# A change to a kernel

A Trainium2 kernel in Tile. Each change is traced through the code before it is run; then its result is given, and at the end why.

## The inputs

From the reference program:

~~~python
kernel_name = 'mk_gps_d1_gnn_r8_cf39e1'
~~~

The reference program's inputs, by name, type and shape:

~~~text
x: float32 [12500, 256]
src: int32 [200000]
dst: int32 [200000]
edge_weight: float32 [200000]
L0_gnn_W: float32 [256, 256]
L0_gnn_b: float32 [256]
L0_mix_Wqkv: float32 [1536, 256]
L0_mix_Wout: float32 [256, 512]
L0_mix_bout: float32 [256]
L0_ffn_gate_w: float32 [256, 8]
L0_ffn_gate_b: float32 [8]
L0_ffn_w1: float32 [8, 256, 1024]
L0_ffn_b1: float32 [8, 1024]
L0_ffn_w2: float32 [8, 1024, 256]
L0_ffn_b2: float32 [8, 256]
~~~

## The kernel

This version passes the check below. Parts that the changes do not touch are left out, as marked.

~~~python
from contextlib import ExitStack
import concourse.bass as bass
import concourse.tile as tile
from concourse import mybir
from concourse.bass import ds
from concourse._compat import with_exitstack
F32 = mybir.dt.float32
F32R = mybir.dt.float32r
BF = mybir.dt.bfloat16
I32 = mybir.dt.int32
AF = mybir.ActivationFunctionType
OP = mybir.AluOpType
AX = mybir.AxisListType
PSUM = bass.MemoryType.PSUM
DRAM = bass.MemoryType.DRAM
Off = bass.IndirectOffsetOnAxis
N, D, NE = 12500, 256, 200000
# ... lines 18 to 24 stand in the diff
R = 128
NT = -(-N // R)
RL = N - (NT - 1) * R
NS = -(-NB // 4) * 4
EB = 125
EC = NE // EB
# ... lines 31 to 41 stand in the diff
JR = 256
NOJOB = E * ES
# ... lines 44 to 50 left out
def gps_layer(ctx: ExitStack, tc: tile.TileContext, x, src, dst, ew, gW, gb, Wqkv, Wout, bout,
              gate_w, gate_b, w1, b1, w2, b2, out):
    nc = tc.nc
    V, S, G, T, SY = nc.vector, nc.scalar, nc.gpsimd, nc.tensor, nc.sync
# ... lines 55 to 66 stand in the diff
    dif = cst.tile([128, 128], I32, name="dif")
    G.iota(dif, pattern=[[1, 128]], base=0, channel_multiplier=-1)
    ident = cst.tile([128, 128], F32, name="ident")
    V.tensor_scalar(ident, dif, 0.0, None, op0=OP.is_equal)
# ... lines 71 to 73 left out
    V.tensor_scalar(lows, dif, 0.0, None, op0=OP.is_gt)
    V.scalar_tensor_tensor(lows, identb, HOT, lows, op0=OP.mult, op1=OP.add)
    lowi = cst.tile([128, 128], BF, name="lowi")
    V.tensor_scalar(lowi, dif, 0.0, None, op0=OP.is_ge)
# ... lines 78 to 80 left out
    G.iota(iof, pattern=[[1, 128]], base=0, channel_multiplier=0, allow_small_or_imprecise_dtypes=True)
# ... lines 82 to 84 left out
    G.iota(ut_i, pattern=[[-1, CT], [1, CT + 1]], base=0, channel_multiplier=0)
    U = cst.tile([128, CT, CT + 1], BF, name="U")
    V.tensor_scalar(U, ut_i, 0.0, None, op0=OP.is_gt)
# ... lines 88 to 94 left out
    first = cst.tile([2, 1], F32, name="first")
# ... lines 96 to 105 left out
    def split(hi, lo, v):
        S.activation(hi, v, AF.Copy)
        V.tensor_tensor(lo, v, hi, op=OP.subtract)
    HL = ((0, 0), (0, 1), (1, 0))
    def mul3(p, lhs, rhs, first=True, last=True):
        for i, (h, k) in enumerate(HL):
            for c in range(2):
# ... lines 113 to 173 stand in the diff
    sbh = ep.tile([EB, EC], BF, name="sbh")
    wv = ep.tile([EB, EC], F32, name="wv")
    SY.dma_start(wv, ew.rearrange("(p c) -> p c", p=EB))
    with tc.tile_pool(name="ep0", bufs=1) as ep0:
# ... lines 178 to 185 left out
        V.tensor_scalar(sb, sb, MAGIC, None, op0=OP.add)
        V.tensor_scalar(sb, sb, MAGIC, None, op0=OP.subtract)
        V.tensor_copy(sbh, sb)
# ... lines 189 to 203 stand in the diff
    O, Of, cc, oi, cb, Rm = {}, {}, {}, {}, {}, {}
    def wide(a, n):
        return a.rearrange("p (g t) -> p g t", t=4)[:, :, None, :].to_broadcast([EB, 4, n, 4])
    def sort_one(c):
        cs = slice(c * CT, (c + 1) * CT)
        O[c] = so.tile([EB, 4, NS, 4], BF, name="O", bufs=5)
# ... lines 210 to 216 stand in the diff
        cc[c] = so.tile([NS, CT], BF, name="cc")
# ... lines 218 to 233 stand in the diff
            pc = sps.tile([EB, 4, NS], F32, name="pc")
            T.matmul(pc, lows[:EB, :EB], O[c][:, g].rearrange("p s t -> p t s"), start=True, stop=False)
# ... lines 236 to 249 left out
        R = so.tile([EB, 4, RC, 4], BF, name="R")
# ... lines 251 to 260 left out
    def sort_place(c):
        pm = sps.tile([NS, RC, 2], F32, name="pq")
        for t in range(CT):
            T.matmul(pm, Of[c][:, t // 4, t % 4, :], Rm[c][:, t // 4, t % 4], start=(t == 0), stop=(t == CT - 1))
        ms = so.tile([NS, RC, 2], F32, name="ms", bufs=3)
# ... lines 266 to 272 stand in the diff
        for i in range(NCH + 5):
            if 0 <= i - 5 < NCH:
                sort_store(i - 5, ms.pop(i - 5))
# ... lines 276 to 285 left out
            if i < NCH:
                pf[i] = sort_hot(i)
            if 0 <= i - 2 < NCH:
# ... lines 289 to 297 stand in the diff
                SY.dma_start(xg[g][:, :nb], x[g * R:(g + nb) * R].rearrange("(b p) d -> p b d", p=R))
                return
            V.memset(xg[g][:, nb - 1], 0.0)
# ... lines 301 to 310 stand in the diff
                V.bn_stats(st[:, b], xg[g][:, b])
            for b in range(nb):
# ... lines 313 to 368 stand in the diff
    aps = ctx.enter_context(tc.tile_pool(name="aps", bufs=1, space=PSUM))
    ml, gt, sel, acc, old = {}, {}, {}, {}, {}
    LEAD = 10
    now = dict(P=0.0, E=0.0, V=0.0, A=0.0)
    def spend(cost):
        for k, c in zip("EVA", cost):
            if c:
                now[k] = max(now[k], now["P"]) + c
    def fits(cost):
# ... lines 378 to 384 stand in the diff
                self.done = True
                return False
            if c is None:
                return False
# ... lines 389 to 442 stand in the diff
            select(k, i)
        for i in range(nt):
            q, r = divmod(i, GB * tb)
            if r == GB * tb // 2 and (q + 1) * GB < NB:
                lists(k, q + 1)
            if i + LEAD < nt:
# ... lines 449 to 474 stand in the diff
                sq[b] = at.tile([R, 16, DH], F32, name="sq")
            p = aps.tile([R, 512], F32, name="kvp", bufs=2)
            mul3(p, lambda h, c: xt[b][:, h, c, :], lambda h, c: WkvT[:, h, c, u * 512:(u + 1) * 512])
            S.activation(sq[b][:, u * 8:u * 8 + 8, :].rearrange("p a b -> p (a b)"), p, AF.Square)
            S.activation(kv[b][:, u], p, AF.Copy)
        def var(b):
            ss[b] = at.tile([R, 16], F32, name="ss")
            V.tensor_reduce(ss[b], sq.pop(b), axis=AX.X, op=OP.add)
            V.tensor_scalar(ss[b], ss[b], 1.0 / DH, EPS, op0=OP.mult, op1=OP.add)
            V.tensor_tensor(ss[b][:, :8], ss[b][:, :8], ss[b][:, 8:], op=OP.mult)
            S.activation(ss[b][:, :8], ss[b][:, :8], AF.Sqrt)
        def scale(b):
            s = ss.pop(b)
            V.reciprocal(s[:, :8], s[:, :8])
            v = kv[b][:, 1].rearrange("p (a b) -> p a b", a=8)
            V.tensor_tensor(v, v, s[:, :8, None].to_broadcast([R, 8, DH]), op=OP.mult)
        def dot(b, hh):
            for h in hh:
# ... lines 493 to 527 stand in the diff
            T.matmul(p, db[:, h, :], Wq[:, h, :], start=True, stop=True)
            S.activation(Tt[:, h, :], p, AF.Copy)
            yield (440, 0, 0)
        for c in range(2):
            p = aps.tile([128, D], F32, name="kvp", bufs=2)
            for h in range(4):
                T.matmul(p, Tt[:, h, c * 128:(c + 1) * 128], WoT[:, h, :], start=(h == 0), stop=(h == 3))
            split(Mw[:, 0, c, :], Mw[:, 1, c, :], p)
# ... lines 536 to 567 stand in the diff
    V.tensor_copy(bad, o2)
    ecst.close()
# ... lines 570 to 578 stand in the diff
                w_i = fb.tile([EB, 1], F32, name="w_i")
# ... lines 580 to 586 stand in the diff
                pe = fbp.tile([EB, EB], F32, name="pe")
                T.matmul(pe, s_f.to_broadcast([EB, EB]), ident[:EB, :EB], start=True, stop=True)
                eq = fb.tile([EB, EB], F32, name="eq")
                V.tensor_scalar(eq, pe, s_f, None, op0=OP.is_equal)
                pq = fbp.tile([EB, D], F32, name="pq")
                T.matmul(pq, eq, m, start=True, stop=True)
                low = fb.tile([EB, EB], F32, name="low")
# ... lines 594 to 596 left out
                V.tensor_reduce(du, low, axis=AX.X, op=OP.add)
                V.tensor_scalar(du, du, BIG, None, op0=OP.mult)
# ... lines 599 to 607 stand in the diff
    gwt = rp.tile([128, 2, E], F32, name="gwt", bufs=1)
    SY.dma_start(gwt, gate_w.rearrange("(a p) e -> p a e", p=128))
    gbt = rp.tile([128, E], F32, name="gbt", bufs=1)
# ... lines 611 to 615 left out
    base = rp.tile([128, E], F32, name="base", bufs=1)
    V.tensor_scalar(base, iof[:, :E], float(ES), -1.0, op0=OP.mult, op1=OP.add)
    tok = rp.tile([128, 1], F32, name="tok", bufs=1)
    G.iota(tok, pattern=[[1, 1]], base=1, channel_multiplier=1, allow_small_or_imprecise_dtypes=True)
    there = rp.tile([128, 1], F32, name="there", bufs=1)
    V.tensor_scalar(there, tok, float(RL), None, op0=OP.is_le)
    RG = 4
    NG = -(-NT // RG)
    A = {}
    snap = {}
    sent = [0]
    kept = [0]
# ... lines 628 to 630 left out
        return a[:R, None, :].to_broadcast([R, RG, E])
# ... lines 632 to 652 stand in the diff
        if j == 0:
            A["row", q] = rp.tile([R, RG, RW], F32, name="row", bufs=3)
            A["mv", q] = rp.tile([R, RG, 2], F32, name="rmv", bufs=3)
        row = A["row", q]
        V.tensor_tensor(row[:, j:j + 2, D:2 * D], A.pop(("py", i)), A.pop(("e", i)), op=OP.add)
        st = rp.tile([R, 2, 6], F32, name="rst")
        for b in range(2):
            V.bn_stats(st[:, b], row[:, j + b, D:2 * D])
        for b in range(2):
            V.bn_aggr(A["mv", q][:, j + b], st[:, b])
        if j + 2 == nr(q):
            n = nr(q)
            A["rs", q] = rp.tile([R, RG], F32, name="rrs")
            S.activation(A["rs", q][:, :n], A["mv", q][:, :n, 1], AF.Sqrt, bias=epsc[:R])
            if q == NG - 1:
                n -= 1
                SY.dma_start(out[(NT - 1) * R:], row[:RL, n, D:2 * D])
            SY.dma_start(out[q * RG * R:(q * RG + n) * R].rearrange("(b p) d -> p b d", p=R), row[:, :n, D:2 * D])
    def norm(q):
        rs, mv, row = A.pop(("rs", q)), A.pop(("mv", q)), A["row", q]
# ... lines 673 to 677 left out
    def turn(i):
        q, j = i // 2, i % 2 * 2
        p = A["pt", i] = cps.tile([128, 2, 2, R], F32, name="pl")
        for b in range(2):
            for c in range(2):
                T.transpose(p[:, b, c, :], A["row", q][:, j + b, c * 128:(c + 1) * 128], ident)
# ... lines 684 to 687 left out
        pl = A["pl", i] = cps.tile([R, 2, E], F32, name="pl")
# ... lines 689 to 702 left out
        V.tensor_reduce(mx, lg, axis=AX.X, op=OP.max)
        V.tensor_tensor(lg, lg, bc(mx), op=OP.subtract)
# ... lines 705 to 710 left out
        V.tensor_reduce(sm, lg, axis=AX.X, op=OP.add)
        V.reciprocal(sm, sm)
        V.tensor_tensor(lg, lg, bc(sm), op=OP.mult)
        V.tensor_reduce(pr, lg, axis=AX.X, op=OP.max)
        V.tensor_tensor(t3, lg, bc(pr), op=OP.is_equal)
        V.tensor_tensor(t3, t3, bce(rev), op=OP.mult)
        V.tensor_reduce(sm, t3, axis=AX.X, op=OP.max)
        oh = A["oh", q] = rp.tile([R, RG, E], F32, name="oh", bufs=3)
        V.tensor_tensor(oh, bce(rev), bc(sm), op=OP.is_equal)
# ... lines 720 to 740 left out
        V.tensor_tensor(t3, t3, oh, op=OP.mult)
        V.tensor_reduce(s, t3, axis=AX.X, op=OP.add)
        V.tensor_tensor(t3, oh, bce(lim), op=OP.mult)
        V.tensor_reduce(e_, t3, axis=AX.X, op=OP.add)
        V.tensor_tensor(e_, s, e_, op=OP.is_ge)
        si = A["si", q] = rp.tile([R, RG], I32, name="rsi", bufs=3)
        V.scalar_tensor_tensor(si, e_, BIG, s, op0=OP.mult, op1=OP.add)
# ... lines 748 to 751 left out
    def send(q, j):
        if not (0 <= q < NG and j < nr(q)):
            return
        G.indirect_dma_start(out=rb_d[:, :], out_offset=Off(ap=A["si", q][:, j:j + 1], axis=0),
                             in_=A["row", q][:, j], in_offset=None, bounds_check=NOJOB - 1, oob_is_err=False)
        now["P"] += 1045
        if j == nr(q) - 1:
            del A["si", q], A["row", q]
            sent[0] = q + 1
    def route_gen():
        npair = NT // 2
        def ready(i):
            return kept[0] * B >= min(N, 2 * (i + 1) * R) or kept[0] == NB
        for i in range(2):
            while not ready(i):
# ... lines 767 to 772 stand in the diff
                prev = 0 <= k < npair
                if i < npair:
                    if i + 2 < npair:
                        while not ready(i + 2):
# ... lines 777 to 792 stand in the diff
                send(q - 2, 2 * j + 1)
# ... lines 794 to 806 left out
    done = rp.tile([1, E], F32, name="done", bufs=1)
# ... lines 808 to 819 left out
        V.tensor_tensor(av, counts, est, op=OP.subtract)
        V.tensor_scalar(av, av, float(CAP), float(JR - 1) if last else 0.0, op0=OP.min, op1=OP.add)
        V.tensor_scalar(av, av, 1.0 / JR, -(JR - 1) / (2.0 * JR), op0=OP.mult, op1=OP.add)
        V.tensor_scalar(av, av, MAGIC, None, op0=OP.add)
        V.scalar_tensor_tensor(av, av, MAGIC, done, op0=OP.subtract, op1=OP.subtract)
        V.tensor_tensor(x3, incl, av[:, None, :].to_broadcast([1, E, E]), op=OP.mult)
        V.tensor_reduce(pr, x3, axis=AX.X, op=OP.add)
        jj = iof[:1, :W]
        V.tensor_tensor(cm, pr[:, None, :].to_broadcast([1, W, E]), jj[:, :, None].to_broadcast([1, W, E]), op=OP.is_le)
        V.tensor_reduce(ej, cm, axis=AX.X, op=OP.add)
        V.tensor_tensor(w3, cm, pr[:, None, :].to_broadcast([1, W, E]), op=OP.mult)
        V.tensor_reduce(tj, w3, axis=AX.X, op=OP.max)
        V.tensor_tensor(w3, ej[:, :, None].to_broadcast([1, W, E]), iof[:1, None, :E].to_broadcast([1, W, E]), op=OP.is_equal)
        V.tensor_tensor(w3, w3, done[:, None, :].to_broadcast([1, W, E]), op=OP.mult)
        V.tensor_reduce(dj, w3, axis=AX.X, op=OP.add)
        V.tensor_tensor(dj, dj, tj, op=OP.subtract)
        V.tensor_tensor(dj, dj, jj, op=OP.add)
        job = rp.tile([1, 2, W], I32, name="job", bufs=3)
        V.tensor_scalar(tj, ej, float(ES), None, op0=OP.mult)
        V.scalar_tensor_tensor(tj, dj, float(JR), tj, op0=OP.mult, op1=OP.add)
        V.tensor_scalar(job[:, 0], tj, float(NOJOB), None, op0=OP.min)
        V.tensor_scalar(job[:, 1], ej, float(E - 1), None, op0=OP.min)
        V.tensor_tensor(pr, pr, av, op=OP.subtract)
        V.tensor_scalar(pr, pr, -1.0, float(n), op0=OP.mult, op1=OP.add)
        V.tensor_scalar(pr, pr, 0.0, None, op0=OP.max)
        V.tensor_tensor(pr, pr, av, op=OP.min)
        V.tensor_tensor(done, done, pr, op=OP.add)
# ... lines 847 to 850 left out
    def job_load(n, job, k):
# ... lines 852 to 858 stand in the diff
        b2t = xp.tile([2, D], F32R, name="b2t", bufs=3)
        SY.dma_start(b2t.bitcast(F32), b2_d[ds(ev, 1)].rearrange("e h d -> (e h) d"))
        JB[n] = dict(rt=rt, ev=ev, b1=b1t, b2=b2t)
# ... lines 862 to 868 left out
    def w_part(n, k, p, lo):
        j = JB[n]
        if k == 1:
            if p == 0 and not lo:
                j["w1"] = fx["pool"].tile([128, 2, 2, F], F32R, name="w1h", bufs=1)
# ... lines 874 to 879 left out
    def half(lo, h, l, v):
        if lo:
            V.tensor_tensor(l, v, h, op=OP.subtract)
        else:
            S.activation(h, v, AF.Copy)
# ... lines 885 to 887 left out
        p = j["px"] = aps.tile([128, 2, 2, 128], F32, name="dots")
# ... lines 889 to 898 left out
        j["ph", p] = ph = aps.tile([128, 2, JR], F32, name="kvp", bufs=2)
# ... lines 900 to 914 left out
            j["py"] = aps.tile([128, 2, D], F32, name="acc")
# ... lines 916 to 927 left out
    def job_out(n, i):
        j = JB[n]
        xp = fx["pool"]
        y, rt = j["y"][:, i], j["rt"][:, i]
        if i == 0:
            j["u"] = xp.tile([128, 2, D], F32, name="u")
            j["tj"] = xp.tile([128, 2], I32, name="tj")
            ti = xp.tile([128, 2], F32, name="ti")
            V.tensor_scalar(ti, j["rt"][:, :, 2 * D + 1], 0.0, BIG, op0=OP.is_equal, op1=OP.mult)
# ... lines 937 to 945 stand in the diff
        V.tensor_tensor(u, u, rt[:, D:2 * D], op=OP.add)
    def job_put(n, i):
        j = JB[n]
        G.indirect_dma_start(out=out, out_offset=Off(ap=j["tj"][:, i:i + 1], axis=0), in_=j["u"][:, i], in_offset=None,
                             bounds_check=N - 1, oob_is_err=False)
# ... lines 951 to 953 left out
    def job_gen():
# ... lines 955 to 972 left out
        for t in range(-12, 8 * NJ + 20):
# ... lines 974 to 1002 left out
            m, r = divmod(t - 1, 8)
            if r < 4 and is_job(m):
# ... lines 1005 to 1011 stand in the diff
                w_load(m, 2, r)
            if r >= 4 and is_job(m + 1):
                while not load(m + 1):
# ... lines 1015 to 1018 left out
    def work(limit):
        n = 0
        while n < limit and fits((1, 1, 1)):
            n += 1
            if not ag.done:
                if ag.step():
                    continue
                if ag.done:
                    wcst.close()
                    fx["stack"] = ctx.enter_context(ExitStack())
                    fx["pool"] = fx["stack"].enter_context(tc.tile_pool(name="xp", bufs=2, side="right"))
                continue
            p = rg.step()
            if fits((1, 1, 1)):
# ... lines 1033 to 1042 stand in the diff
        work(4)
_INS = ["x", "src", "dst", "edge_weight", "L0_gnn_W", "L0_gnn_b", "L0_mix_Wqkv", "L0_mix_Wout", "L0_mix_bout",
# ... lines 1045 to 1060 left out
~~~

## The check

Each version is built for the chip and then run in the instruction-level simulator with its race detector on. The run must end, and the outputs must be finite and agree with the reference within bounds. A version can fail by a data race, a semaphore race, a deadlock, NaN or inf, wrong values, a read of memory that it has not written, or a refusal by the build. The simulator fills memory that was never written with NaN and refuses most reads of bytes that still belong to an earlier tile. Tile gives a tile its slot at its first write; tiles of one tag take their slots in the order in which the code first writes them, while other ready work may be reordered; a deadlock over slots is found when the kernel is built.

## Change 1, to the kernel above

~~~diff
--- before.py
+++ after.py
@@ -18,7 +18,7 @@
 H, DH = 8, 64
 E, F, CAP = 8, 1024, 1954
 EPS = 1e-5
-B = 118
+B = 115
 NB = -(-N // B)
 NL = N - (NB - 1) * B
 NP = NB * B
@@ -31,11 +31,11 @@
 CT = 16
 NCH = EC // CT
 RC = 48
-CH = (28, NCH - 28)
-TB = (5, 12)
-LCAP = tuple(t * 128 for t in TB)
-LROW = tuple(c + RC for c in LCAP)
-LRR = tuple(-(-NS * r // (64 * RC)) * 64 * RC for r in LROW)
+CH = (0, 16, 46, NCH)
+TB = (0, 2, 6, 16)
+LCAP = TB[-1] * 128
+LROW = LCAP + RC
+LRR = -(-NS * LROW // (64 * RC)) * 64 * RC
 GB = 12
 RW = 2 * D + 2
 ES = 2048
@@ -55,12 +55,12 @@
     ctx.enter_context(tc.manual_schedule())
     cst = ctx.enter_context(tc.tile_pool(name="cst", bufs=1))
     dram = ctx.enter_context(tc.tile_pool(name="dram", bufs=1, space=DRAM))
-    z_d = dram.tile([NT * R, D], F32, name="z_d")
-    e1_d = dram.tile([NP, D], F32, name="e1_d")
+    xn_d = dram.tile([NT * R, D], F32, name="xn_d")
+    h_d = dram.tile([NP, D], F32, name="h_d")
     b1_d = dram.tile([E, 128, F // 128], F32, name="b1_d")
     b2_d = dram.tile([E, 2, D], F32, name="b2_d")
     xt_d = dram.tile([NT, 128, 4 * R], F32, name="xt_d")
-    L_d = [dram.tile([LRR[k] // RC, 2 * RC], F32, name=f"L{k}_d") for k in range(2)]
+    L_d = dram.tile([LRR // RC, 2 * RC], F32, name="L_d")
     rb_d = dram.tile([RBR, RW], F32, name="rb_d")
     def bcast(ap, p, n, off=0):
         return bass.AP(tensor=ap.tensor, offset=ap.offset + off, ap=[[0, p], [1, n]])
@@ -113,61 +113,16 @@
                 T.matmul(p, lhs(h, c), rhs(k, c), start=(first and i == 0 and c == 0), stop=(last and i == 2 and c == 1))
     Mw = cst.tile([128, 2, 2, D], F32R, name="Mw")
     ga = ctx.enter_context(tc.tile_pool(name="ga", bufs=2))
-    zr = ga.tile([128, 1024], F32, name="zr", bufs=1)
+    zr = ga.tile([128, 512], F32, name="zr", bufs=1)
     G.memset(zr, 0.0)
     def zero_fill(v):
         v = v.rearrange("a b -> (a b)").rearrange("(p q) -> p q", p=128)
         per = v.shape[1]
-        for q in range(0, per, 1024):
-            n = min(per, q + 1024) - q
+        for q in range(0, per, 512):
+            n = min(per, q + 512) - q
             SY.dma_start(v[:, q:q + n], zr[:, :n])
             yield
-    wcst = ctx.enter_context(ExitStack())
-    wp = wcst.enter_context(tc.tile_pool(name="wp", bufs=1, side="right"))
-    WgT = wp.tile([128, 2, 2, D], F32R, name="WgT")
-    WkvT = wp.tile([128, 2, 2, 2 * H * DH], F32R, name="WkvT")
-    WoT = wp.tile([128, 4, D], F32, name="WoT")
-    Wq = wp.tile([128, 4, D], F32, name="Wq")
-    with tc.tile_pool(name="pw", bufs=2) as pw, tc.tile_pool(name="pwp", bufs=2, space=PSUM) as pwp:
-        wg = pw.tile([128, 2, D], F32, name="wg")
-        SY.dma_start(wg, gW.rearrange("(a p) c -> p a c", p=128))
-        SY.dma_start(Wq, Wqkv[0:512].rearrange("(a p) c -> p a c", p=128))
-        wo = pw.tile([128, 2, 512], F32, name="wo")
-        SY.dma_start(wo, Wout.rearrange("(a p) c -> p a c", p=128))
-        cent = pw.tile([128, 128], F32, name="cent")
-        V.tensor_copy(cent, ident)
-        for h in range(2):
-            hs = slice(h * 64, h * 64 + 64)
-            V.tensor_scalar(cent[hs, hs], cent[hs, hs], -1.0 / DH, None, op0=OP.add)
-        wkv = pw.tile([128, 8, D], F32, name="wkv")
-        SY.dma_start(wkv, Wqkv[512:1536].rearrange("(a p) c -> p a c", p=128))
-        for a in range(2):
-            p = pwp.tile([128, 2, 128], F32, name="p")
-            for c in range(2):
-                T.transpose(p[:, c, :], wg[:, a, c * 128:(c + 1) * 128], ident)
-            split(WgT[:, 0, :, a * 128:(a + 1) * 128], WgT[:, 1, :, a * 128:(a + 1) * 128], p)
-        for a in range(4):
-            p = pwp.tile([128, 2, 128], F32, name="p")
-            for c in range(2):
-                T.transpose(p[:, c, :], wo[:, c, a * 128:(a + 1) * 128], ident)
-            S.activation(WoT[:, a, :], p.rearrange("p a b -> p (a b)"), AF.Copy)
-        for a in range(8):
-            p = pwp.tile([128, 2, 128], F32, name="p")
-            for c in range(2):
-                T.matmul(p[:, c, :], wkv[:, a, c * 128:(c + 1) * 128], cent, start=True, stop=True)
-            split(WkvT[:, 0, :, a * 128:(a + 1) * 128], WkvT[:, 1, :, a * 128:(a + 1) * 128], p)
-        b1r = pw.tile([E * F // 128, 128], F32, name="b1r")
-        SY.dma_start(b1r, b1.rearrange("e (f p) -> (e f) p", p=128))
-        pb = pwp.tile([128, 2, 128], F32, name="p")
-        T.transpose(pb[:, 0, :64], b1r, ident[:64, :64])
-        b1t = pw.tile([128, E, F // 128], F32, name="b1t")
-        S.activation(b1t.rearrange("p a b -> p (a b)"), pb[:, 0, :64], AF.Copy)
-        SY.dma_start(b1_d.rearrange("e p f -> p e f"), b1t)
-        b2r = pw.tile([E, D], F32, name="b2r")
-        SY.dma_start(b2r, b2)
-        b2h = pw.tile([E, 2, D], F32R, name="b2h")
-        split(b2h[:, 0], b2h[:, 1], b2r)
-        SY.dma_start(b2_d, b2h.bitcast(F32))
+    WgT = cst.tile([128, 2, 2, D], F32R, name="WgT")
     ecst = ctx.enter_context(ExitStack())
     ep = ecst.enter_context(tc.tile_pool(name="ep", bufs=1))
     key = ep.tile([EB, EC], F32, name="key")
@@ -189,15 +144,22 @@
         V.scalar_tensor_tensor(sf, sb, -float(B), sf, op0=OP.mult, op1=OP.add)
         V.tensor_copy(key, di)
         V.scalar_tensor_tensor(key, key, 128.0, sf, op0=OP.mult, op1=OP.add)
-    for k in range(2):
-        for _ in zero_fill(L_d[k]):
-            pass
-    cnt = cst.tile([NS, 4], F32, name="cnt")
+    for _ in zero_fill(L_d):
+        pass
+    cnt = cst.tile([NS, 2], F32, name="cnt")
     V.memset(cnt, 0.0)
-    lbase = cst.tile([NS, 2], F32, name="lbase")
-    for k in range(2):
-        G.iota(lbase[:, k:k + 1], pattern=[[1, 1]], base=0, channel_multiplier=2 * LROW[k],
-               allow_small_or_imprecise_dtypes=True)
+    lbase = cst.tile([NS, 1], F32, name="lbase")
+    G.iota(lbase, pattern=[[1, 1]], base=0, channel_multiplier=2 * LROW, allow_small_or_imprecise_dtypes=True)
+    wcst = ctx.enter_context(ExitStack())
+    wp = wcst.enter_context(tc.tile_pool(name="wp", bufs=1, side="right"))
+    WkvT = wp.tile([128, 2, 2, 2 * H * DH], F32R, name="WkvT")
+    WoT = wp.tile([128, 4, D], F32, name="WoT")
+    Wq = wp.tile([128, 4, D], F32, name="Wq")
+    wg = wp.tile([128, 2, D], F32, name="wg")
+    wo = wp.tile([128, 2, 512], F32, name="wo")
+    wkv = wp.tile([128, 8, D], F32, name="wkv")
+    b1r = wp.tile([E * F // 128, 128], F32, name="b1r")
+    b2r = wp.tile([E, D], F32, name="b2r")
     scst = ecst.enter_context(ExitStack())
     so = scst.enter_context(tc.tile_pool(name="so", bufs=2))
     sps = scst.enter_context(tc.tile_pool(name="sps", bufs=2, space=PSUM, side="right"))
@@ -210,7 +172,6 @@
         V.tensor_tensor(O[c], io4[:EB, None, :NS].to_broadcast([EB, 4, NS, 4]), wide(sbh[:, cs], NS),
                         op=OP.is_equal)
     def sort_hot(c):
-        k = int(c >= CH[0])
         pf = sps.tile([NS, CT + 1], F32, name="pq")
         for t in range(CT):
             T.matmul(pf, O[c][:, t // 4, :, t % 4], U[:EB, t, :], start=(t == 0), stop=(t == CT - 1))
@@ -218,16 +179,14 @@
         S.activation(cc[c], pf[:, :CT], AF.Copy)
         oi[c] = so.tile([NS, 1], I32, name="oi", bufs=6)
         of = so.tile([NS, 1], F32, name="of")
-        V.tensor_scalar(of, cnt[:, 0:1], float(LCAP[k]), 2.0, op0=OP.min, op1=OP.mult)
-        V.tensor_add(oi[c], of, lbase[:, k:k + 1])
+        V.tensor_scalar(of, cnt[:, 0:1], float(LCAP), 2.0, op0=OP.min, op1=OP.mult)
+        V.tensor_add(oi[c], of, lbase)
         return pf
     def sort_sum(c, pf):
         V.tensor_add(cnt[:, 0:1], cnt[:, 0:1], pf[:, CT:CT + 1])
         V.tensor_tensor(cnt[:, 1:2], cnt[:, 1:2], pf[:, CT:CT + 1], op=OP.max)
-        if c == CH[0] - 1 or c == NCH - 1:
-            k = int(c >= CH[0])
-            V.tensor_copy(cnt[:, 2 + k:3 + k], cnt[:, 0:1])
-            V.memset(cnt[:, 0:1], 0.0)
+        if c + 1 in CH[1:-1]:
+            V.tensor_scalar(cnt[:, 0:1], cnt[:, 0:1], 128.0 * TB[CH.index(c + 1)], None, op0=OP.max)
     def sort_count(c):
         cb[c] = so.tile([EB, 4, NS, 4], BF, name="cb")
         for g in range(4):
@@ -266,7 +225,7 @@
         S.activation(ms, pm, AF.Copy)
         return ms
     def sort_store(c, ms):
-        G.indirect_dma_start(out=L_d[int(c >= CH[0])][:, :], out_offset=Off(ap=oi.pop(c)[:, :1], axis=1),
+        G.indirect_dma_start(out=L_d[:, :], out_offset=Off(ap=oi.pop(c)[:, :1], axis=1),
                              in_=ms.rearrange("p a b -> p (a b)"), in_offset=None)
     def sort_gen():
         pf, ms = {}, {}
@@ -289,9 +248,9 @@
                 sort_rank(i - 2)
             yield max(0, i - 4)
     sg = sort_gen()
-    with tc.tile_pool(name="zp", bufs=2) as zp, tc.tile_pool(name="zps", bufs=2, space=PSUM) as zps:
-        xg, mv, rs, xn, zs, pt, px = {}, {}, {}, {}, {}, {}, {}
-        def z_load(g):
+    with tc.tile_pool(name="zp", bufs=2) as zp:
+        xg, mv, rs, xn = {}, {}, {}, {}
+        def ln_load(g):
             nb = min(4, NT - g)
             xg[g] = zp.tile([R, 4, D], F32, name="xg", bufs=3)
             if g + nb < NT:
@@ -301,10 +260,8 @@
             if nb > 1:
                 SY.dma_start(xg[g][:, :nb - 1], x[g * R:(NT - 1) * R].rearrange("(b p) d -> p b d", p=R))
             SY.dma_start(xg[g][:RL, nb - 1], x[(NT - 1) * R:])
-        def z_stats(g):
+        def ln_stats(g):
             nb = min(4, NT - g)
-            if g + 8 < NT:
-                z_load(g + 8)
             st = zp.tile([R, 4, 6], F32, name="st")
             mv[g] = zp.tile([R, 4, 2], F32, name="mv")
             for b in range(nb):
@@ -313,56 +270,43 @@
                 V.bn_aggr(mv[g][:, b], st[:, b])
             rs[g] = zp.tile([R, 2, 4], F32, name="rs")
             S.activation(rs[g][:, 0, :nb], mv[g][:, :nb, 1], AF.Sqrt, bias=epsc[:R])
-        def z_norm(g):
+        def ln_norm(g):
             nb = min(4, NT - g)
             r = rs.pop(g)
             V.reciprocal(r[:, 0, :nb], r[:, 0, :nb])
             V.scalar_tensor_tensor(r[:, 1, :nb], mv.pop(g)[:, :nb, 0], -1.0, r[:, 0, :nb], op0=OP.mult, op1=OP.mult)
-            xn[g] = zp.tile([R, 4, D], F32, name="xn")
+            xn = zp.tile([R, 4, D], F32, name="xn")
             for b in range(nb):
-                S.activation(xn[g][:, b], xg[g][:, b], AF.Identity, bias=r[:, 1, b:b + 1], scale=r[:, 0, b:b + 1])
+                S.activation(xn[:, b], xg[g][:, b], AF.Identity, bias=r[:, 1, b:b + 1], scale=r[:, 0, b:b + 1])
             xg.pop(g)
-            zs[g] = zp.tile([R, 4, D], F32, name="zs")
-        def z_turn(b):
-            p = zps.tile([128, 2, R], F32, name="pt")
-            for c in range(2):
-                T.transpose(p[:, c, :], xn[b // 4 * 4][:, b % 4, c * 128:(c + 1) * 128], ident[:R, :R])
-            pt[b] = zp.tile([128, 2, 2, R], F32R, name="xt", bufs=5)
-            S.activation(pt[b][:, 0], p, AF.Copy)
-            px[b] = p
-        def z_low(b):
-            V.tensor_tensor(pt[b][:, 1], px.pop(b), pt[b][:, 0], op=OP.subtract)
-            SY.dma_start(xt_d[b], pt[b].rearrange("p h a b -> p (h a b)").bitcast(F32))
-        def z_mul(b):
-            g, j = b // 4 * 4, b % 4
-            pz = zps.tile([R, D], F32, name="pz")
-            t = pt.pop(b)
-            mul3(pz, lambda h, c: t[:, h, c, :], lambda h, c: WgT[:, h, c, :])
-            S.activation(zs[g][:, j], pz, AF.Copy)
-            if b == NT - 1 or j == 3:
-                nb = min(4, NT - g)
-                SY.dma_start(z_d[g * R:(g + nb) * R].rearrange("(b p) d -> p b d", p=R), zs[g][:, :nb])
-        def z_gen():
-            z_load(0)
-            z_load(4)
-            for i in range(NT + 9):
-                if i % 4 == 0 and i < NT:
-                    z_stats(i)
-                if i % 4 == 2 and 0 <= i - 2 < NT:
-                    z_norm(i - 2)
-                if 0 <= i - 8 < NT:
-                    z_mul(i - 8)
-                if 0 <= i - 6 < NT:
-                    z_low(i - 6)
-                if 0 <= i - 5 < NT:
-                    z_turn(i - 5)
+            SY.dma_start(xn_d[g * R:(g + nb) * R].rearrange("(b p) d -> p b d", p=R), xn[:, :nb])
+        def ln_gen():
+            ln_load(0)
+            ln_load(4)
+            for g in range(0, NT + 4, 4):
+                if g < NT:
+                    if g + 8 < NT:
+                        ln_load(g + 8)
+                    ln_stats(g)
                 yield
-        zg = z_gen()
+                if 0 <= g - 4 < NT:
+                    ln_norm(g - 4)
+                yield
+        zg = ln_gen()
+        next(zg)
+        for a, v in ((wg, gW.rearrange("(a p) c -> p a c", p=128)), (wo, Wout.rearrange("(a p) c -> p a c", p=128)),
+                     (Wq, Wqkv[0:512].rearrange("(a p) c -> p a c", p=128)),
+                     (wkv, Wqkv[512:1536].rearrange("(a p) c -> p a c", p=128)),
+                     (b1r, b1.rearrange("e (f p) -> (e f) p", p=128)), (b2r, b2)):
+            SY.dma_start(a, v)
+        sdone0 = lns = 0
         for k in sg:
-            next(zg, None)
-            next(zg, None)
-            if k == CH[0]:
+            sdone0 += 1
+            if k == CH[1]:
                 break
+            while lns < 56 * sdone0 / (2 * CH[1]):
+                lns += 1
+                next(zg, None)
         for _ in zg:
             pass
     at = wcst.enter_context(tc.tile_pool(name="at", bufs=2, side="right"))
@@ -378,7 +322,7 @@
         return all(now[k] <= now["P"] + 1500 for k, c in zip("EVA", cost) if c)
     class Stream:
         def __init__(self, gen):
-            self.gen, self.cost, self.done = gen, (0, 0, 0), False
+            self.gen, self.done = gen, False
         def step(self):
             c = next(self.gen, "end")
             if c == "end":
@@ -389,54 +333,57 @@
             spend(c)
             return True
     def lists(k, q):
-        tb = TB[k]
+        tb = TB[k + 1] - TB[k]
         ng = min(GB, NB - q * GB)
-        mt = ml[k, "mt", q] = ga.tile([128, GB, tb, 2], F32, name="mt", padded_shape=[128, GB, max(TB), 2])
-        lv = bass.AP(tensor=L_d[k].tensor, offset=L_d[k].offset + q * GB * LROW[k] * 2,
-                     ap=[[2 * tb, 128], [2 * LROW[k], ng], [1, 2 * tb]])
+        mt = ml[k, "mt", q] = ga.tile([128, GB, tb, 2], F32, name="mt", padded_shape=[128, GB, max(TB[2] - TB[1], TB[3] - TB[2]), 2])
+        lv = bass.AP(tensor=L_d.tensor, offset=L_d.offset + (q * GB * LROW + TB[k] * 128) * 2,
+                     ap=[[2 * tb, 128], [2 * LROW, ng], [1, 2 * tb]])
         SY.dma_start(mt[:, :ng].rearrange("p a b c -> p a (b c)"), lv)
-        ki = ga.tile([128, GB, tb], I32, name="ki", padded_shape=[128, GB, max(TB)])
+        ki = ga.tile([128, GB, tb], I32, name="ki", padded_shape=[128, GB, max(TB[2] - TB[1], TB[3] - TB[2])])
         V.tensor_copy(ki[:, :ng], mt[:, :ng, :, 0])
-        ds_ = ml[k, "dst", q] = ga.tile([128, GB, tb], I32, name="dsti", padded_shape=[128, GB, max(TB)])
+        ds_ = ml[k, "dst", q] = ga.tile([128, GB, tb], I32, name="dsti", padded_shape=[128, GB, max(TB[2] - TB[1], TB[3] - TB[2])])
         V.tensor_scalar(ds_[:, :ng], ki[:, :ng], 7, None, op0=OP.logical_shift_right)
         V.tensor_scalar(ki[:, :ng], ki[:, :ng], 127, None, op0=OP.bitwise_and)
-        sl = ml[k, "sl", q] = ga.tile([128, GB, tb], F32, name="sl", padded_shape=[128, GB, max(TB)])
+        sl = ml[k, "sl", q] = ga.tile([128, GB, tb], F32, name="sl", padded_shape=[128, GB, max(TB[2] - TB[1], TB[3] - TB[2])])
         V.tensor_copy(sl[:, :ng], ki[:, :ng])
     def fetch(k, i):
-        b, t = divmod(i, TB[k])
+        b, t = divmod(i, TB[k + 1] - TB[k])
         q, j = divmod(b, GB)
         gt[i] = ga.tile([128, D], F32, name="g", bufs=LEAD + 2)
-        G.indirect_dma_start(out=gt[i], out_offset=None, in_=z_d[:, :],
+        G.indirect_dma_start(out=gt[i], out_offset=None, in_=xn_d[:, :],
                              in_offset=Off(ap=ml[k, "dst", q][:, j, t:t + 1], axis=0))
         now["P"] = max(now["P"], now["E"] - 8000, now["V"] - 8000) + 1045
     def select(k, i):
-        b, t = divmod(i, TB[k])
+        b, t = divmod(i, TB[k + 1] - TB[k])
         q, j = divmod(b, GB)
         sel[i] = ga.tile([128, B], F32, name="s1", bufs=5)
         V.tensor_scalar(sel[i], iof[:, :B], ml[k, "sl", q][:, j, t:t + 1], ml[k, "mt", q][:, j, t, 1:2],
                         op0=OP.is_equal, op1=OP.mult)
         spend((0, 160, 0))
-    def load_old(k, b):
-        old[b] = ga.tile([B, D], F32, name="old", bufs=4)
+    def rows_of(v, p):
+        n = min(2, NB - 2 * p)
+        return v[2 * p * B:(2 * p + n) * B].rearrange("(b r) d -> r b d", r=B), n
+    def load_old(k, p):
+        if k and 2 * p < NB:
+            old[p] = ga.tile([B, 2, D], F32, name="old", bufs=3)
+            v, n = rows_of(h_d, p)
+            SY.dma_start(old[p][:, :n], v)
+    def keep(k, p):
+        v, n = rows_of(h_d, p)
+        e = ga.tile([B, 2, D], F32, name="new")
+        a = acc.pop(p)
         if k:
-            SY.dma_start(old[b], e1_d[b * B:(b + 1) * B])
-            return
-        nb = B
-        if b == NB - 1:
-            nb = NL
-            V.memset(old[b], 0.0)
-        SY.dma_start(old[b][:nb], x[b * B:b * B + nb])
-    def keep(b):
-        e = ga.tile([B, D], F32, name="new", bufs=3)
-        V.tensor_tensor(e, acc.pop(b), old.pop(b), op=OP.add)
-        SY.dma_start(e1_d[b * B:(b + 1) * B], e)
-        spend((0, 340, 0))
+            V.tensor_tensor(e[:, :n], a[:, :n], old.pop(p)[:, :n], op=OP.add)
+            spend((0, 600, 0))
+        else:
+            S.activation(e[:, :n], a[:, :n], AF.Copy)
+            spend((0, 0, 550))
+        SY.dma_start(v, e[:, :n])
     def gather(k, pool, nacc, beside):
-        tb = TB[k]
+        tb = TB[k + 1] - TB[k]
         nt = NB * tb
         lists(k, 0)
         load_old(k, 0)
-        load_old(k, 1)
         for i in range(LEAD):
             fetch(k, i)
         for i in range(2):
@@ -449,26 +396,67 @@
                 fetch(k, i + LEAD)
             if i + 2 < nt:
                 select(k, i + 2)
-            b, t = divmod(i, tb)
+            p, t = divmod(i, 2 * tb)
             if t == 0:
-                if b + 2 < NB:
-                    load_old(k, b + 2)
-                acc[b] = pool.tile([B, D], F32, name="acc", bufs=nacc)
-            T.matmul(acc[b], sel.pop(i), gt.pop(i), start=(t == 0), stop=(t == tb - 1))
+                load_old(k, p + 1)
+                acc[p] = pool.tile([B, 2, D], F32, name="acc", bufs=nacc)
+            T.matmul(acc[p][:, t // tb], sel.pop(i), gt.pop(i), start=(t % tb == 0), stop=(t % tb == tb - 1))
             spend((440, 0, 0))
-            if nacc == 1 and t == tb - 1:
-                keep(b)
-            if nacc > 1 and t == 1 and b:
-                keep(b - 1)
+            if nacc == 1 and (t == 2 * tb - 1 or i == nt - 1):
+                keep(k, p)
+            if nacc > 1 and t == 1 and p:
+                keep(k, p - 1)
             beside(i, nt)
         if nacc > 1:
-            keep(NB - 1)
+            keep(k, (NB - 1) // 2)
     def attn_gen():
+        cent = wp.tile([128, 128], F32, name="cent")
+        V.tensor_copy(cent, ident)
+        for h in range(2):
+            hs = slice(h * 64, h * 64 + 64)
+            V.tensor_scalar(cent[hs, hs], cent[hs, hs], -1.0 / DH, None, op0=OP.add)
+        for a in range(8):
+            p = aps.tile([128, 2, 128], F32, name="kvp", bufs=2)
+            for c in range(2):
+                T.matmul(p[:, c, :], wkv[:, a, c * 128:(c + 1) * 128], cent, start=True, stop=True)
+            split(WkvT[:, 0, :, a * 128:(a + 1) * 128], WkvT[:, 1, :, a * 128:(a + 1) * 128], p)
+            yield (440, 400, 400)
+        for a in range(2):
+            p = aps.tile([128, 2, 128], F32, name="kvp", bufs=2)
+            for c in range(2):
+                T.transpose(p[:, c, :], wg[:, a, c * 128:(c + 1) * 128], ident)
+            split(WgT[:, 0, :, a * 128:(a + 1) * 128], WgT[:, 1, :, a * 128:(a + 1) * 128], p)
+            yield (250, 400, 400)
+        for a in range(4):
+            p = aps.tile([128, 2, 128], F32, name="kvp", bufs=2)
+            for c in range(2):
+                T.transpose(p[:, c, :], wo[:, c, a * 128:(a + 1) * 128], ident)
+            S.activation(WoT[:, a, :], p.rearrange("p a b -> p (a b)"), AF.Copy)
+            yield (250, 0, 400)
+        pb = aps.tile([128, 2, 128], F32, name="kvp", bufs=2)
+        T.transpose(pb[:, 0, :64], b1r, ident[:64, :64])
+        b1t = wp.tile([128, E, F // 128], F32, name="b1t")
+        S.activation(b1t.rearrange("p a b -> p (a b)"), pb[:, 0, :64], AF.Copy)
+        SY.dma_start(b1_d.rearrange("e p f -> p e f"), b1t)
+        b2h = wp.tile([E, 2, D], F32R, name="b2h")
+        split(b2h[:, 0], b2h[:, 1], b2r)
+        SY.dma_start(b2_d, b2h.bitcast(F32))
+        yield (150, 300, 500)
         dots = aps.tile([128, 4, 128], F32, name="dots")
-        xt, sq, kv, ss = {}, {}, {}, {}
+        xa, xt, px, sq, kv, ss = {}, {}, {}, {}, {}, {}
         def load(b):
-            xt[b] = at.tile([128, 2, 2, R], F32R, name="axt", bufs=4)
-            SY.dma_start(xt[b].rearrange("p h a b -> p (h a b)").bitcast(F32), xt_d[b])
+            xa[b] = at.tile([R, D], F32, name="xa", bufs=4)
+            SY.dma_start(xa[b], xn_d[b * R:(b + 1) * R])
+        def turn(b):
+            p = px[b] = aps.tile([128, 2, R], F32, name="kvp", bufs=2)
+            a = xa.pop(b)
+            for c in range(2):
+                T.transpose(p[:, c, :], a[:, c * 128:(c + 1) * 128], ident)
+            xt[b] = at.tile([128, 2, 2, R], F32R, name="axt", bufs=3)
+            S.activation(xt[b][:, 0], p, AF.Copy)
+        def low(b):
+            V.tensor_tensor(xt[b][:, 1], px.pop(b), xt[b][:, 0], op=OP.subtract)
+            SY.dma_start(xt_d[b], xt[b].rearrange("p h a r -> p (h a r)").bitcast(F32))
         def half(b, u):
             if u == 0:
                 kv[b] = at.tile([R, 2, 512], F32, name="kv", bufs=3)
@@ -493,35 +481,40 @@
                 hs = slice(h * 128, h * 128 + 128)
                 T.matmul(dots[:, h, :], kv[b][:, 0, hs], kv[b][:, 1, hs], start=(b == 0 and h == 0),
                          stop=(b == NT - 1 and h == 3), skip_group_check=True)
+        def is_tile(b):
+            return 0 <= b < NT
         load(0)
         load(1)
-        for i in range(NT + 2):
+        for i in range(NT + 3):
             if i + 2 < NT:
                 load(i + 2)
-            if i < NT:
-                half(i, 0)
+            if is_tile(i):
+                turn(i)
+                yield (250, 0, 300)
+            if is_tile(i - 1):
+                half(i - 1, 0)
+            if is_tile(i):
+                low(i)
+            yield (1330, 340, 1050)
+            if is_tile(i - 2):
+                var(i - 2)
+            if is_tile(i - 3):
+                dot(i - 3, (0, 1))
+            yield (440, 1300, 100)
+            if is_tile(i - 1):
+                half(i - 1, 1)
             yield (1330, 0, 1050)
-            if 0 <= i - 1 < NT:
-                var(i - 1)
-            yield (0, 1300, 100)
-            if 0 <= i - 2 < NT:
-                dot(i - 2, (0, 1))
-            yield (440, 0, 0)
-            if i < NT:
-                half(i, 1)
-            yield (1330, 0, 1050)
-            if 0 <= i - 1 < NT:
-                scale(i - 1)
-            yield (0, 650, 0)
-            if 0 <= i - 2 < NT:
-                dot(i - 2, (2, 3))
-            yield (440, 0, 0)
-        db = at.tile([128, 4, 128], F32, name="db", bufs=1)
+            if is_tile(i - 2):
+                scale(i - 2)
+            if is_tile(i - 3):
+                dot(i - 3, (2, 3))
+            yield (440, 650, 0)
+        db = at.tile([128, 4, 128], F32, name="sq")
         V.memset(db, 0.0)
         for u in range(2):
             us = slice(u * 64, u * 64 + 64)
             S.activation(db[us, :, us], dots[us, :, us], AF.Copy, scale=1.0 / N)
-        Tt = at.tile([128, 4, D], F32, name="Tt", bufs=1)
+        Tt = at.tile([128, 4, D], F32, name="kv", bufs=3)
         yield (0, 0, 0)
         for h in range(4):
             p = aps.tile([128, D], F32, name="kvp", bufs=2)
@@ -536,32 +529,33 @@
             yield (1750, 300, 300)
     ag = Stream(attn_gen())
     zrg = zero_fill(rb_d)
-    left = 2 * (NCH + 5) - 2 * (CH[0] + 5)
-    sdone = [0]
-    def beside_first(i, n):
-        if i % 4 == 0:
+    left = [2 * (CH[k + 1] + 5) for k in range(3)]
+    sdone = [sdone0]
+    def beside_sort(k, i, n):
+        if i % 3 == 0:
             next(zrg, None)
-        while sdone[0] < left * (i + 1) / n:
+        w0, w1 = left[k], left[k + 1]
+        while sdone[0] < w0 + (w1 - w0) * (i + 1) / n:
             sdone[0] += 1
             next(sg, None)
             spend((1600, 1300, 3400) if sdone[0] % 2 else (3400, 3700, 200))
         while not ag.done and fits((1, 1, 1)):
             if not ag.step():
                 break
-    gather(0, aps, 1, beside_first)
+    for k in range(2):
+        gather(k, aps, 1, lambda i, n: beside_sort(k, i, n))
     for g in (sg, zrg):
         for _ in g:
             pass
-    ov = so.tile([NS, 3], F32, name="ov")
+    ov = so.tile([NS, 2], F32, name="ov")
     V.tensor_scalar(ov[:, 0:1], cnt[:, 1:2], float(RC), None, op0=OP.is_gt)
-    for k in range(2):
-        V.tensor_scalar(ov[:, k + 1:k + 2], cnt[:, 2 + k:3 + k], float(LCAP[k]), None, op0=OP.is_gt)
-    po = sps.tile([3, NS], F32, name="pq")
+    V.tensor_scalar(ov[:, 1:2], cnt[:, 0:1], float(LCAP), None, op0=OP.is_gt)
+    po = sps.tile([2, NS], F32, name="pq")
     T.matmul(po, ov, ident[:NS, :NS], start=True, stop=True)
-    o1 = so.tile([3, 1], F32, name="o1")
+    o1 = so.tile([2, 1], F32, name="o1")
     V.tensor_reduce(o1, po, axis=AX.X, op=OP.max)
-    po2 = sps.tile([1, 3], F32, name="pq")
-    T.matmul(po2, o1, ident[:3, :3], start=True, stop=True)
+    po2 = sps.tile([1, 2], F32, name="pq")
+    T.matmul(po2, o1, ident[:2, :2], start=True, stop=True)
     o2 = so.tile([1, 1], F32, name="o2")
     V.tensor_reduce(o2, po2, axis=AX.X, op=OP.max)
     bad = cst.tile([1, 1], I32, name="bad")
@@ -570,9 +564,9 @@
     badv = nc.values_load(bad[0:1, 0:1], min_val=0, max_val=1)
     with tc.If(badv > 0):
         with tc.tile_pool(name="fb", bufs=1) as fb, tc.tile_pool(name="fbp", bufs=1, space=PSUM) as fbp:
-            for _ in zero_fill(L_d[1]):
-                pass
-            SY.dma_start(e1_d[:N], x)
+            for v in (L_d, h_d):
+                for _ in zero_fill(v):
+                    pass
             with tc.For_i(0, EC) as i:
                 s_i = fb.tile([EB, 1], I32, name="s_i")
                 d_i = fb.tile([EB, 1], I32, name="d_i")
@@ -580,7 +574,7 @@
                 for t, a in ((s_i, src), (d_i, dst), (w_i, ew)):
                     SY.dma_start(t, a.rearrange("(c p) -> c p", p=EB)[ds(i, 1), :].rearrange("c p -> p c"))
                 m = fb.tile([EB, D], F32, name="m")
-                G.indirect_dma_start(out=m, out_offset=None, in_=z_d[:, :], in_offset=Off(ap=d_i[:, :1], axis=0))
+                G.indirect_dma_start(out=m, out_offset=None, in_=xn_d[:, :], in_offset=Off(ap=d_i[:, :1], axis=0))
                 V.tensor_scalar(m, m, w_i, None, op0=OP.mult)
                 s_f = fb.tile([EB, 1], F32, name="s_f")
                 V.tensor_copy(s_f, s_i)
@@ -599,9 +593,9 @@
                 w_x = fb.tile([EB, 1], I32, name="w_x")
                 V.tensor_tensor(w_x, du, s_f, op=OP.add)
                 cur = fb.tile([EB, D], F32, name="cur")
-                G.indirect_dma_start(out=cur, out_offset=None, in_=e1_d[:, :], in_offset=Off(ap=s_i[:, :1], axis=0))
+                G.indirect_dma_start(out=cur, out_offset=None, in_=h_d[:, :], in_offset=Off(ap=s_i[:, :1], axis=0))
                 V.tensor_add(cur, cur, pq)
-                G.indirect_dma_start(out=e1_d[:, :], out_offset=Off(ap=w_x[:, :1], axis=0), in_=cur, in_offset=None,
+                G.indirect_dma_start(out=h_d[:, :], out_offset=Off(ap=w_x[:, :1], axis=0), in_=cur, in_offset=None,
                                      bounds_check=N - 1, oob_is_err=False)
     rp = ctx.enter_context(tc.tile_pool(name="rp", bufs=2))
     cps = ctx.enter_context(tc.tile_pool(name="cps", bufs=1, space=PSUM))
@@ -632,21 +626,32 @@
     def nr(q):
         return min(RG, NT - q * RG)
     def load_pair(i):
-        A["xt", i] = rp.tile([128, 2, 2, 2, R], F32R, name="xt", bufs=3)
+        A["xt", i] = rp.tile([128, 2, 2, 2, R], F32R, name="xt")
         SY.dma_start(A["xt", i].rearrange("p b h a r -> p b (h a r)").bitcast(F32),
                      xt_d[2 * i:2 * i + 2].rearrange("b p f -> p b f"))
-        e = A["e", i] = rp.tile([R, 2, D], F32, name="e", bufs=3)
-        if 2 * i + 2 < NT:
-            SY.dma_start(e, e1_d[2 * i * R:(2 * i + 2) * R].rearrange("(b p) d -> p b d", p=R))
-            return
-        V.memset(e[:, 1], 0.0)
-        SY.dma_start(e[:, 0], e1_d[2 * i * R:(2 * i + 1) * R])
-        SY.dma_start(e[:RL, 1], e1_d[(2 * i + 1) * R:N])
+        for k, v in (("h", h_d), ("e", x)):
+            e = A[k, i] = rp.tile([R, 2, D], F32, name=k, bufs=2 if k == "h" else 3)
+            if 2 * i + 2 < NT:
+                SY.dma_start(e, v[2 * i * R:(2 * i + 2) * R].rearrange("(b p) d -> p b d", p=R))
+                continue
+            V.memset(e[:, 1], 0.0)
+            SY.dma_start(e[:, 0], v[2 * i * R:(2 * i + 1) * R])
+            SY.dma_start(e[:RL, 1], v[(2 * i + 1) * R:N])
+    def turn_h(i):
+        h = A.pop(("h", i))
+        p = A["ph", i] = cps.tile([128, 2, 2, R], F32, name="pl")
+        for b in range(2):
+            for c in range(2):
+                T.transpose(p[:, b, c, :], h[:, b, c * 128:(c + 1) * 128], ident)
+    def turned_h(i):
+        ht = A["ht", i] = rp.tile([128, 2, 2, 2, R], F32R, name="ht")
+        split(ht[:, 0], ht[:, 1], A.pop(("ph", i)))
     def mix(i):
         py = A["py", i] = cps.tile([R, 2, D], F32, name="py")
-        xt = A.pop(("xt", i))
+        xt, ht = A.pop(("xt", i)), A.pop(("ht", i))
         for b in range(2):
             mul3(py[:, b], lambda h, c: xt[:, b, h, c, :], lambda h, c: Mw[:, h, c, :], last=False)
+            mul3(py[:, b], lambda h, c: ht[:, h, b, c, :], lambda h, c: WgT[:, h, c, :], first=False, last=False)
             T.matmul(py[:, b], ones2[:, :R], bhl, start=False, stop=True)
     def stat(i):
         q, j = i // 2, i % 2 * 2
@@ -767,6 +772,10 @@
                 yield None
             load_pair(i)
             yield (0, 0, 0)
+        turn_h(0)
+        yield (500, 0, 0)
+        turned_h(0)
+        yield (0, 600, 600)
         for q in range(NG + 2):
             for j in range(2):
                 i, k = 2 * q + j, 2 * (q - 1) + j
@@ -777,16 +786,20 @@
                             yield None
                         load_pair(i + 2)
                     mix(i)
-                    yield (1560, 0, 0)
+                    yield (2800, 0, 0)
+                send(q - 2, 2 * j)
+                if i + 1 < npair:
+                    turn_h(i + 1)
+                    yield (500, 0, 0)
+                    turned_h(i + 1)
+                if i < npair:
+                    stat(i)
+                    yield (0, 2100, 600)
                 if prev:
                     turn(k)
-                    send(q - 2, 2 * j)
-                    yield (250, 0, 0)
+                    yield (500, 0, 0)
                     turned(k)
-                if i < npair:
-                    stat(i)
-                    yield (0, 1500, 600)
-                if prev:
+                    yield (0, 0, 600)
                     logit(k)
                     yield (120, 0, 0)
                     bias(k)
@@ -852,7 +865,7 @@
         rv = nc.sync.value_load(job[0:1, 0, k:k + 1], min_val=0, max_val=NOJOB)
         ev = nc.sync.value_load(job[0:1, 1, k:k + 1], min_val=0, max_val=E - 1)
         xp = fx["pool"]
-        rt = xp.tile([128, 2, RW], F32, name="rt", bufs=4)
+        rt = xp.tile([128, 2, RW], F32, name="rt", bufs=3)
         SY.dma_start(rt, rb_d[ds(rv, JR)].rearrange("(a p) c -> p a c", p=128))
         b1t = xp.tile([128, 8], F32, name="b1t", bufs=3)
         SY.dma_start(b1t, b1_d[ds(ev, 1)].rearrange("e p f -> p (e f)"))
@@ -937,9 +950,9 @@
             V.scalar_tensor_tensor(j["tj"], j["rt"][:, :, 2 * D + 1], -1.0, ti, op0=OP.add, op1=OP.add)
         u = j["u"][:, i]
         V.tensor_scalar(u, y, FMAX, 1.0e4, op0=OP.is_gt, op1=OP.mult)
-        v = xp.tile([128, D], F32, name="v")
+        v = xp.tile([128, D], F32, name="v", bufs=1)
         V.tensor_scalar(v, y, -FMAX, -1.0e4, op0=OP.is_lt, op1=OP.mult)
-        fin = xp.tile([128, D], I32, name="fin")
+        fin = xp.tile([128, D], I32, name="fin", bufs=1)
         V.tensor_scalar(fin, y, 0.0, 0.0, op0=OP.mult, op1=OP.is_equal)
         V.tensor_tensor(u, u, v, op=OP.add)
         V.copy_predicated(u, fin, y)
@@ -1005,7 +1018,7 @@
                 h_part(m, r, False)
             if s == 0 and is_job(n - 1):
                 y_part(n - 1)
-            if s >= 5:
+            if s == 7:
                 load(n + 2)
             m, r = divmod(t + 4, 8)
             if r < 4 and is_job(m):
@@ -1033,10 +1046,9 @@
                 p = jg.step() or p
             return
     def beside_second(i, n):
-        tb = TB[1]
-        kept[0] = max(0, (i - 1) // tb)
+        kept[0] = i // (2 * (TB[3] - TB[2])) * 2
         work(4)
-    gather(1, cps, 2, beside_second)
+    gather(2, cps, 2, beside_second)
     kept[0] = NB
     while not (rg.done and jg.done):
         now["P"] += 1045
~~~

### Trace

**Step 1. The diff, hunk by hunk.**
- `B` 118→115, so NB = 109, NL = 80, NP = 12535, NS = 112.
- One list `L_d` replaces two: `CH = (0, 16, 46, 100)`, `TB = (0, 2, 6, 16)`, LCAP 2048, LROW 2096.
- DRAM: `z_d`→`xn_d`, `e1_d`→`h_d`.
- `zr` is halved; weight preparation moves into `attn_gen`; `WgT` moves to `cst`; `cnt` has 2 columns, `lbase` 1.
- Sort: one base; at chunks 16 and 46 `cnt` is raised to 256 and 768.
- The z pipeline becomes layer-norm only, writing `xn_d`.
- `gather` works on pairs of blocks, `acc` [B, 2, D], with three phases and `h_d` as running sum.
- Attention transposes its own `xa`; `db` and `Tt` reuse tags `sq` and `kv`.
- Fallback zeroes `L_d` and `h_d`.
- Route: `turn_h`, `turned_h` (tag `pl`), a second `mul3` in `mix`; job buffers shrink.
- `beside_second` computes `kept[0]` anew; `gather(2, cps, 2, ...)`.

**Step 2. Do the list positions of a phase hold final data?** Chunks 0–15 hold 32000 edges, about 294 per bucket. `V.tensor_scalar(cnt[:, 0:1], ..., 128.0 * TB[CH.index(c + 1)], ..., op0=OP.max)` raises shorter rows to 256, so every later store starts at 256 or above. The gap reads zeros from `zero_fill(L_d)` or from a store's tail. Phase 0 reads positions 0–255, phase 1 256–767, phase 2 768–2047. The final mean is about 1835 per bucket against 2048. A store ends at most at 2048 + 48 = LROW.

**Step 3. Are the chunks stored by then?** The printed yield gives i − 4 after storing chunk i − 5; k = 16 comes at i = 20 with chunk 15 stored. With two yields a trip, `sdone0` is 41, one below `left[0]` = 42. `left` = [42, 102, 210]; at the last trip `w0 + (w1 - w0) * (i + 1) / n` is exactly 102, then 210 = 2·105. The middle yield stands in an unprinted line, but the old formula `2 * (CH[0] + 5)` agrees with two yields.

**Step 4. PSUM accumulation in `acc[p]`.** 2·256·4 = 2048 B, one bank. The second half's `start` clears the bits of the whole bank, but the first half has had its `stop` by then. The Trainium skill's PSUM page says `first_mm` clears bits, not data, so the finished half stays. For the last pair p = 54, t runs only 0..tb−1 and `rows_of` gives n = 1, rows 12420–12534; `i == nt - 1` keeps it.

**Step 5. Banks.** In the first phases `aps` takes acc 1, kvp 2, dots 1; `sps` takes pq 2, pc 2, with `pc` at 4·112·4 = 1792 B. That is eight. Later `cps` takes pl 1, py 1, acc 2 beside the four of `aps`: eight again.

**Step 6. Slots in attention.** Could `turn(i)` starve? It holds one `kvp`, `half(i - 1, 0)` takes the other, then `low(i)` frees the first before `half(i - 1, 1)`. `kv` live at trip i: i−3, i−2, i−1, three of three; `dot(i - 3, (2, 3))` ends the oldest before the next `half`. `sq`: two of two. `db` (2048 B) fits a `sq` slot of 4096 B; `Tt` is 4096 B like `kv`.

**Step 7. New operands and names.** `xn_d` is written for all 98 blocks, the pad rows from a memset tile, before `for _ in zg` ends. `WgT` is written in `attn_gen` and read in `mix`, which `work` reaches only once `ag.done` is true. `ht[:, h, b, c, :]` and `WgT[:, h, c, :]` both contract 128 input channels. In route, each `pl` tile is consumed (`turned_h`, `turned`, `bias`, `slot`) before the next is written. In `mix` the two groups of `py` follow one another.

**Step 8. Space.** Beside the gather `wp` grows to about 43 KB, while `at` shrinks to about 31 KB and `zr` by 2 KB. The total cannot be formed, since many `so` and `cst` tiles are in left-out lines.

**Step 9. Does `kept` tell the truth in phase 2?** The old line was `kept[0] = max(0, (i - 1) // tb)`, with `keep(b - 1)` issued at `t == 1`. At i = tb·b this gave b − 1, and only at tb·b + 1, after the keep, b. The new line is `kept[0] = i // (2 * (TB[3] - TB[2])) * 2`, which is i // 20 · 2. The new keep is `if nacc > 1 and t == 1 and p: keep(k, p - 1)`, at i = 20p + 1.

First trips: i = 0..19 give 0. At i = 20, t = 0: the matmul opens `acc[1]`, no keep is issued, then `beside(i, nt)` sets `kept[0]` = 2. Blocks 0 and 1 are kept only at i = 21. Middle: i = 400 gives 40, but pair 19 (rows 4370–4599) is written at i = 401. So for one trip in twenty the claim is a pair too high.

**Step 10. Is that trip used?** `ready(m)` asks `kept[0] * B >= 2 * (m + 1) * R`, i.e. 230p ≥ 256(m + 1). For m = 0, p = 2: at i = 40 `kept[0]` = 4, 460 ≥ 256 holds, while only rows 0–229 have been kept. If `rg` is parked at `yield None`, `work(4)` resumes it and `load_pair(0)` reads `h_d` rows 0–255; rows 230–255 still hold the sum of phases 0 and 1. In general the smallest p meeting the test has 230(p − 1) < 256(m + 1), so a load on that trip always takes stale rows.

Is `rg` parked then? A block pair costs 20 fetches of 1045, about 20.9 µs; a route pair books roughly 4–5 µs of TensorE, so route may catch up and wait on `ready`. `rg.step()` also comes before the jobs. `fits` may refuse some of these trips when jobs load the engines, or attention may still be finishing early on, but there are 49 route pairs.

**Step 11. What kind of failure?** `kept` is a Python gate at trace time, so the load is traced ahead of `keep`'s DMA. Tile orders the later write after that read, hence no race. The bytes were written in phases 0 and 1, so neither NaN nor unwritten memory appears. Those rows lack positions 768–2047, over half of a node's messages. That shifts `py`, `out` and the routing, finite but wrong.

**Step 12. Forecast.** The early `kept[0]` at i = 20p is the one fault found, and it is likely to be hit for many pairs. The build's space is the remaining uncertainty. Wrong values are expected.

Verdict before the run: it gives wrong values (chance of passing: 12 in 100).

### Result

The version deadlocked.

~~~text
DeadlockException: Deadlock detected!
Tile xg_1638 (needed by I-1639, InstMemset from kernel.py::259) is waiting for a slot of tag 'xg' (without tag= or offset=, a tile's tag is its name) of pool 'zp' (bufs=3); all of that tag's slots are held by xg_1443, xg_1503, xg_1578.
If the tiles on a line above must be live at the same time, raise bufs= for their tag or give some of them another tag.
  line 1069, in kernel: with tile.TileContext(nc) as tc:
~~~

## Trying a fix

The message says that the V memset of `xg_1638` needs a fourth `xg` slot while three earlier tiles hold all three. It matches group 96, traced at `g` = 88: `ln_load(g + 8)` comes while 84, 88 and 92 are live. Group 84 is freed only by `ln_norm(84)`, after the next yield, whose `V.reciprocal` is queued behind that memset. The old `z_norm` ran two trips after its stats, before the next load; the changed loop delays it past the load. Other groups begin with a DMA, which can wait without blocking V. The load has to follow the norm that frees its slot; moving it costs no space, unlike a fourth buffer. The early claim of step 9 is a separate fault behind this one: `kept[0]` runs ahead of `keep`, so it is mended too.

~~~diff
--- before.py
+++ after.py
@@ -286,10 +286,10 @@
             for g in range(0, NT + 4, 4):
                 if g < NT:
-                    if g + 8 < NT:
-                        ln_load(g + 8)
                     ln_stats(g)
                 yield
                 if 0 <= g - 4 < NT:
                     ln_norm(g - 4)
+                if g + 8 < NT:
+                    ln_load(g + 8)
                 yield
         zg = ln_gen()
@@ -1047,5 +1047,5 @@
             return
     def beside_second(i, n):
-        kept[0] = i // (2 * (TB[3] - TB[2])) * 2
+        kept[0] = max(0, (i - 1) // (2 * (TB[3] - TB[2])) * 2)
         work(4)
     gather(2, cps, 2, beside_second)
~~~

At `g` = 88 the memset now follows `ln_norm(84)`, so only 88 and 92 remain beside 96: three tiles in three slots. Each group is still loaded before its stats. `kept[0]` stays 0 at `i` = 20 and becomes 2 at 21, after `keep`. No buffer is added. The remaining risks are the unformed space total and slots whose uses stand in left-out lines, the shortened job buffers above all. Chance of passing: 66 in 100.

The patched version passed the check.

The run confirms that the `xg` cycle is gone; no try ran on a chip. The patch cures it: group g+8 is requested one yield later, and the gate opens a trip later. The sentence "The load has to follow the norm that frees its slot" is too strict: with three slots only the load of group 96, whose first write is on `V`, had to follow its norm. The earlier loads begin on `SY` and could wait there for the slot. The `kept[0]` hunk was not tested alone, so "a separate fault" is shown by the code only. In `load_pair`, `xt` with two slots is also written ahead of `mix(i)`, but by a DMA on `SY`, which waits harmlessly.

## Why change 1 failed

The deciding rule, a slot at the first write, is the checker's stated one. That VectorE keeps code order here is inferred from `manual_schedule` and the message. A wait for a slot is then harmless on a queue where nothing that the freeing of the slot needs stands behind it, and fatal on one where something does. Here the last reader of `xg` is an `S.activation`, and it needs the `V.reciprocal` that stands behind the memset.

Before the change, `z_norm(i - 2)` came two trips ahead of the next `z_stats` load, so the slot's last reader and its `V.reciprocal` were always traced before the padding memset.

On a chip. The build stops while the instructions are being ordered, so no program exists and nothing reaches a chip.

The trace in hindsight. No step counted `xg`. Step 1 passes over the place with "The z pipeline becomes layer-norm only", and step 7 mentions "the pad rows from a memset tile" without asking for its slot. Step 6 counted slots only for attention. The printed lines sufficed: `bufs=3`, `ln_load(g + 8)` above `ln_norm(g - 4)`, and a last group whose first write is on `V`.

Steps 9 to 12 made the early `kept[0]` the forecast. The arithmetic holds: at i = 20p the gate counts a pair that `keep` stores only at 20p + 1. That a load falls on that trip was only argued in step 10, so step 12's "likely to be hit for many pairs" was not shown. The patched version mends that line together with the load order, so its pass does not show what the early value alone would have done. Step 12's "Wrong values are expected" was false, since the build stopped first, and its "The build's space is the remaining uncertainty" left out the slots.

To carry over. When a software pipeline is rewritten so that a load moves ahead of the step that frees its oldest buffer, recount the live tiles of that tag against `bufs`. Do it for the last, partial group too, where the first write may be a memset on an engine that the freeing step also needs.
